# A change to a kernel

A Trainium2 kernel in Tile for eight cores. Each change is traced through the code before it is run; then its result is given, and at the end why.

## The inputs

From the reference program:

~~~python
kernel_name = 'mk_adaln_d2_jaxref_r8_0219d5'
~~~

The reference program's inputs, by name, type and shape, before any split over the cores:

~~~text
L0_attn_x: bfloat16 [8, 512, 128]
L0_attn_norm1_g: bfloat16 [128]
L0_attn_norm1_b: bfloat16 [128]
L0_attn_qkv_w: bfloat16 [384, 128]
L0_attn_proj_w: bfloat16 [128, 128]
L0_attn_proj_b: bfloat16 [128]
L0_attn_norm2_g: bfloat16 [128]
L0_attn_norm2_b: bfloat16 [128]
L0_attn_fc1_w: bfloat16 [512, 128]
L0_attn_fc1_b: bfloat16 [512]
L0_attn_fc2_w: bfloat16 [128, 512]
L0_attn_fc2_b: bfloat16 [128]
L0_ffn_Wg: bfloat16 [8, 128, 512]
L0_ffn_Wu: bfloat16 [8, 128, 512]
L0_ffn_Wd: bfloat16 [8, 512, 128]
L0_c: bfloat16 [8, 128]
L0_wmod: bfloat16 [128, 768]
L1_attn_Wqkv: bfloat16 [128, 384]
L1_attn_Wout: bfloat16 [128, 128]
L1_attn_head_scales: bfloat16 [8]
L1_attn_head_dirs: bfloat16 [8, 3]
L1_ffn_Wq: bfloat16 [16, 64, 128]
L1_ffn_Wk: bfloat16 [16, 64, 128]
L1_ffn_Wv: bfloat16 [8, 64, 128]
L1_ffn_Ws: bfloat16 [16, 8, 128]
L1_ffn_Wd: bfloat16 [16, 8, 128]
L1_ffn_Wo: bfloat16 [8, 128, 64]
L1_c: bfloat16 [8, 128]
L1_wmod: bfloat16 [128, 768]
~~~

## The kernel

This version passes the check below. Parts that the changes do not touch are left out, as marked.

~~~python
import concourse.bass as bass
import concourse.tile as tile
from concourse import mybir
dt = mybir.dt
AF = mybir.ActivationFunctionType
OP = mybir.AluOpType
AX = mybir.AxisListType
# ... lines 8 to 32 stand in the diff
            if nbig[0] % 3 == 0:
                return ps.tile(shape, dtype, name="u", tag="u", bufs=1)
            return ps.tile(shape, dtype, name="big", tag="big", bufs=2)
        def big2(shape, dtype=F32):
# ... lines 37 to 66 stand in the diff
        nc.sync.dma_start(out=aout[:], in_=ins["L1_attn_Wout"][:, :])
        hsb = S([8, 1], BF, "hsb")
        nc.sync.dma_start(out=hsb[:], in_=ins["L1_attn_head_scales"].rearrange("(a b) -> a b", b=1))
# ... lines 70 to 80 stand in the diff
        fo = S([128, 8, 64], BF, "fo")
        nc.sync.dma_start(out=fo[:], in_=ins["L1_ffn_Wo"].rearrange("e f d -> f e d"))
        moe_cm = tc.tile_pool(name="moe", bufs=1)
        moe = moe_cm.__enter__()
        Wg, Wu, Wd = [], [], []
        for e in range(8):
            g = moe.tile([128, 512], F32R, name=f"Wg{e}")
            nc.gpsimd.dma_start(out=g[:], in_=ins["L0_ffn_Wg"][e])
            u = moe.tile([128, 512], F32R, name=f"Wu{e}")
            nc.gpsimd.dma_start(out=u[:], in_=ins["L0_ffn_Wu"][e])
# ... lines 91 to 118 stand in the diff
        nc.gpsimd.affine_select(out=nm_q[:], in_=zer[:], pattern=[[-1, 128]], compare_op=OP.is_ge, fill=-1e30, base=0, channel_multiplier=1)
        nm_k = S([128, 128], BF, "nm_k")
        nc.gpsimd.affine_select(out=nm_k[:], in_=zer[:], pattern=[[1, 128]], compare_op=OP.is_ge, fill=-1e30, base=0, channel_multiplier=-1)
        sel_t = []
        for places in (((0, 16), (33, 49)), ((16, 32),), ((0, 16), (16, 32)), ((33, 49),)):
            t = S([128, 4, 2, 64], BF, "selm")
            nc.gpsimd.memset(t[:], 0.0)
            for a, b in places:
                nc.gpsimd.tensor_copy(t[:, :, :, a:b], eye_f[:].rearrange("p (c g d) -> p c g d", c=4, g=2))
# ... lines 128 to 141 stand in the diff
        scf = S([128, 2], F32, "scf")
        nc.vector.tensor_mul(scf[:], sr[:], vec[:, 10:12])
# ... lines 144 to 302 stand in the diff
        nc.vector.tensor_scalar(fog[:], fo[:], col(1, 5), None, OP.mult)
        foT = S([128, 4, 128], BF, "foT")
        tr(foT, [fog[:, 2 * i : 2 * i + 2, :].rearrange("p e d -> p (e d)") for i in range(4)])
        dirf = S([8, 3], F32, "dirf")
        nc.vector.tensor_copy(dirf[:], dirb[:])
        hsf = S([8, 1], F32, "hsf")
        nc.vector.tensor_copy(hsf[:], hsb[:])
        D = S([8, 8, 16], F32, "D")
        nc.gpsimd.memset(D[:], 0.0)
# ... lines 312 to 348 stand in the diff
        va = L([128, 4, 8, 17], dt.float16, "va")
        nc.gpsimd.memset(va[:, :, :, 16:17], 1.0)
        nc.scalar.copy(va[:, :, :, 0:16], vp[:].rearrange("p j (h d) -> p j h d", d=16))
        qst, kst = [], []
        for c in range(4):
            t = big([128, 2, 512])
            mm(t[:, 0, :], QH[:, c].rearrange("p g r -> p (g r)"), q_hi[:], start=True, stop=False)
            mm(t[:, 0, :], QL[:, c].rearrange("p g r -> p (g r)"), q_lo[:], start=False, stop=True)
            mm(t[:, 1, :], KH[:, c].rearrange("p g r -> p (g r)"), k_hi[:], start=True, stop=False)
            mm(t[:, 1, :], KL[:, c].rearrange("p g r -> p (g r)"), k_lo[:], start=False, stop=True)
            q = L([128, 512], BF, f"qst{c}")
            nc.scalar.copy(q[:], t[:, 0, :])
            k = L([128, 512], BF, f"kst{c}")
            nc.vector.tensor_scalar(k[:], t[:, 1, :], onerow[:], None, OP.add)
            qst.append(q), kst.append(k)
# ... lines 364 to 393 stand in the diff
                        mm(sp[:, g, o : o + N], k[HALF[g], kc * 128 : kc * 128 + 128], qm[HALF[g], kc * 128 : 512], start=True, stop=False, skip_group_check=True)
                    for g in range(2):
# ... lines 396 to 401 stand in the diff
                    for kc in range(qi + 1):
# ... lines 403 to 430 stand in the diff
            m1 = LR([128, 64], F32, "m1")
            nc.vector.reduce_max(m1[:], gv, AX.X)
            ism = LR([128, 64, 8], F32, "ism", bufs=1)
            nc.vector.tensor_tensor(ism[:], gv, m1[:].unsqueeze(2).to_broadcast([128, 64, 8]), OP.is_ge)
            gm2 = LR([128, 64, 8], F32, "gm2", bufs=1)
            nc.vector.scalar_tensor_tensor(gm2[:], ism[:], -1e30, gv, OP.mult, OP.add)
            m2 = LR([128, 64], F32, "m2")
            nc.vector.reduce_max(m2[:], gm2[:], AX.X)
            nc.vector.tensor_tensor(dst, gv, m2[:].unsqueeze(2).to_broadcast([128, 64, 8]), OP.is_ge)
            return gp
        selv = L([128, 64, 8], BF, "selv")
        gp = top2(0, selv[:])
        sg_ = L([128, 4, 128], F32, "sg_")
        nc.vector.tensor_scalar(sg_[:], gp[:], -80.0, None, OP.max)
        nc.scalar.activation(sg_[:], sg_[:], AF.Exp, scale=-1.0)
        nc.scalar.activation(sg_[:], sg_[:], AF.Ln, bias=eps[:, 2:3])
        nc.scalar.activation(sg_[:], sg_[:], AF.Exp, scale=-1.0)
        mix = L([128, 4, 16, 8], BF, "mix")
        nc.vector.tensor_mul(mix[:].rearrange("p j h e -> p (j h) e"), sg_[:].rearrange("p j (h e) -> p (j h) e", e=8), selv[:])
# ... lines 450 to 459 stand in the diff
        def scores(qh, c):
            for k2 in range(2):
                sp = big2([128, 2, 2, 256])
                for kk in range(2):
                    kc = 2 * k2 + kk
                    for i in range(2):
                        mm(sp[:, i, kk, :], kTf[HALF[i], c, kc * 128 : kc * 128 + 128], qTf[HALF[i], c, qh * 256 : qh * 256 + 256], start=True, stop=True)
                pt = LR([128, 2, 2, 256], BF, name="pf", tag="pf", bufs=18)
                nc.scalar.activation(pt[:], sp[:], AF.Exp)
                PF[qh, c, k2] = pt
        def vmix(j, hh, eng):
            tm = LR([128, 8, 64, 8], BF, name="tm", bufs=3)
            eng.tensor_tensor(
                tm[:],
                mix[:, j, hh * 8 : hh * 8 + 8, :].unsqueeze(2).to_broadcast([128, 8, 64, 8]),
# ... lines 475 to 505 stand in the diff
            mo2 = LR([128, 8, 4], BF, name="mo2", bufs=4)
            nc.vector.tensor_mul(mo2[:], mo[:, j, :, 4 * c4 : 4 * c4 + 4], rlf[:, j, 4 * c4 : 4 * c4 + 4].unsqueeze(1).to_broadcast([128, 8, 4]))
            to = LR([128, 8, 64, 4], BF, name="to", bufs=3)
            eng.tensor_tensor(
# ... lines 510 to 512 left out
                OP.mult,
# ... lines 514 to 526 left out
        for qh in range(2):
            u = ps.tile([128, 2, 4, 128], F32, name="u", tag="u", bufs=1)
            js = slice(2 * qh, 2 * qh + 2)
            for c4 in range(4):
                an = LR([128, 2, 64, 4], BF, name="an", bufs=3)
                for c in (2 * c4, 2 * c4 + 1):
                    av = p1([128, 2, 2, 65])
                    for i in range(2):
                        for qi in range(2):
                            for kc in range(4):
                                mm(av[:, i, qi, :], PF[qh, c, kc // 2][:, i, kc % 2, qi * 128 : qi * 128 + 128], V[:, kc, 2 * c + i, :], start=kc == 0, stop=kc == 3)
# ... lines 538 to 543 stand in the diff
                    scores(1, 2 * c4)
# ... lines 545 to 561 stand in the diff
                u = ps.tile([128, 4, 128], F32, name="u", tag="u", bufs=1)
                for c4 in range(4):
                    an = LR([128, 64, 4], BF, name="an2", tag="an", bufs=3)
                    for c in (2 * c4, 2 * c4 + 1):
                        sp = big2([128, 2, 512])
                        for i in range(2):
                            mm(sp[:, i, :], qTf[HALF[i], c, j * 128 : j * 128 + 128], kTf[HALF[i], c, :], start=True, stop=True)
                        nm = LR([128, 2], F32, name="nm")
                        nc.vector.tensor_reduce(nm[:], sp[:], AX.X, OP.max, negate=True)
# ... lines 571 to 573 left out
                        pt = big2([128, 2, 4, 128], BF)
# ... lines 575 to 586 left out
                    mix_out(u, c4 == 0, c4 == 3, an[:], j, c4, nc.vector)
                finish(u[:], j)
        every = L([128, 2, 8, 256], BF, "every")
        ov = out.rearrange("r (p j) f -> p r j f", j=4)
        with tc.collective(replica_groups=[list(range(8))], shared_outs=[every[:]], sems=2) as cc:
            incs = []
            for h in range(2):
                incs.append(cc.remote_dma_broadcast_einops(every[:, h], y[:, 2 * h : 2 * h + 2, :].rearrange("p j f -> p (j f)"), remote_sem=cc.sems[h], repeat="R p f -> S p R f"))
            for h in range(2):
# ... lines 596 to 598 stand in the diff
~~~

## The check

Each version is built for the chip and then run in the instruction-level simulator with its race detector on. The run must end, and the outputs must be finite and agree with the reference within bounds. A version can fail by a data race, a semaphore race, a deadlock, NaN or inf, wrong values, a read of memory that it has not written, or a refusal by the build. The simulator fills memory that was never written with NaN and refuses most reads of bytes that still belong to an earlier tile. Tile gives a tile its slot at its first write; tiles of one tag take their slots in the order in which the code first writes them, while other ready work may be reordered; a deadlock over slots is found when the kernel is built. The race detector takes semaphore waits and drains, with what follows from them, as order. Queue order serves between TensorE's matmuls and transposes, except in the row-tile case below; on another engine it does not order a compute instruction's write after an earlier compute instruction's read, whatever the distance. It also counts as data races, when nothing orders them, two engines on one PSUM bank and 32-partition quadrant, reads included; two matmuls from different row tiles of one tiling mode into one bank and quadrant; and two Pool instructions in which different Q7 cores both read or both write the same 16 partitions, the cores being counted from each operand's start partition. A wait on an engine's compute instruction covers its earlier compute instructions. Most reads of SBUF or PSUM bytes last written under another tensor's name are refused, padding included.

## Change 1, to the kernel above

~~~diff
--- before.py
+++ after.py
@@ -8,25 +8,29 @@
 F32, F32R, BF = dt.float32, dt.float32r, dt.bfloat16
 MESH = ("core_a", "core_b", "hbm")
 SET_EXP = "natural_log_exp_and_others"
+HALF = (slice(0, 64), slice(64, 128))
+COLS = (slice(0, 256), slice(256, 512))
 def input_shard_spec():
     return {
         "L0_attn_x": (MESH, None, None),
         "L0_c": (MESH, None),
         "L1_c": (MESH, None),
     }
-def f32(ap):
-    return ap.bitcast(F32)
 def kernel(tc, ins, outs):
     nc = tc.nc
     out = outs[0]
     PS = bass.MemoryType.PSUM
-    with tc.tile_pool(name="sb", bufs=1) as sb, tc.tile_pool(name="rot", bufs=2) as rot, tc.tile_pool(
-        name="ps", bufs=1, space=PS
-    ) as ps:
+    with tc.tile_pool(name="sb", bufs=1) as sb, tc.tile_pool(name="rot", bufs=2) as rot:
         cnt = [0]
+        ps_cm = tc.tile_pool(name="ps0", bufs=1, space=PS)
+        ps = ps_cm.__enter__()
         def S(shape, dtype=BF, name=None):
             cnt[0] += 1
             return sb.tile(shape, dtype, name=f"{name or 't'}_{cnt[0]}")
+        def b1(shape, dtype=F32):
+            return ps.tile(shape, dtype, name="b1", tag="b1", bufs=6)
+        def w1(shape, dtype=F32):
+            return ps.tile(shape, dtype, name="w1", tag="w1", bufs=2)
         nbig = [0]
         def big(shape, dtype=F32):
             nbig[0] += 1
@@ -37,30 +41,46 @@
             return ps.tile(shape, dtype, name="big", tag="big", bufs=2)
         def p1(shape, dtype=F32):
             return ps.tile(shape, dtype, name="p1", tag="p1", bufs=2)
-        p2 = p1
         mm = nc.tensor.matmul
+        nc.scalar.preload_act_table_set(SET_EXP)
+        ones_f = S([128, 128], F32, "ones_f")
+        nc.gpsimd.memset(ones_f[:], 1.0)
+        eye_f = S([128, 128], F32, "eye_f")
+        nc.gpsimd.affine_select(out=eye_f[:], in_=ones_f[:], pattern=[[-1, 128]], compare_op=OP.is_equal, fill=0.0, base=0, channel_multiplier=1)
+        eye = S([128, 128], BF, "eye")
+        nc.vector.tensor_copy(eye[:], eye_f[:])
+        mean_r = S([128, 128], F32R, "mean_r")
+        nc.vector.tensor_scalar(mean_r[:], ones_f[:], 1.0 / 128, None, OP.mult)
+        cen_r = S([128, 128], F32, "cen_r")
+        nc.vector.tensor_scalar(cen_r[:], eye_f[:], -1.0 / 128, None, OP.add)
+        eps = S([128, 3], F32, "eps")
+        nc.vector.memset(eps[:, 0:1], 1e-5)
+        nc.vector.memset(eps[:, 1:2], 1e-6)
+        nc.vector.memset(eps[:, 2:3], 1.0)
+        bd0 = S([128, 16, 8], F32, "bd0")
+        nc.gpsimd.affine_select(out=bd0[:], in_=ones_f[:].rearrange("p (g d) -> p g d", d=8), pattern=[[-8, 16], [0, 8]], compare_op=OP.is_ge, fill=0.0, base=0, channel_multiplier=1)
+        bd = S([128, 16, 8], F32, "bd")
+        nc.gpsimd.affine_select(out=bd[:], in_=bd0[:], pattern=[[8, 16], [0, 8]], compare_op=OP.is_ge, fill=0.0, base=7, channel_multiplier=-1)
+        bdf = bd[:].rearrange("p g d -> p (g d)")
         x_tok = S([128, 4, 128], BF, "x_tok")
-        nc.sync.dma_start(out=x_tok[:], in_=ins["L0_attn_x"][0].rearrange("(j p) d -> p j d", p=128))
-        rows = S([13, 128], BF, "rows")
-        for i, (nm) in enumerate(["L0_attn_norm1_g", "L0_attn_norm1_b", "L0_attn_proj_b", "L0_attn_norm2_g", "L0_attn_norm2_b", "L0_attn_fc2_b"]):
+        nc.sync.dma_start(out=x_tok[:], in_=ins["L0_attn_x"][0].rearrange("(p j) d -> p j d", j=4))
+        rows = S([12, 128], BF, "rows")
+        nc.scalar.dma_start(out=rows[10:11, :], in_=ins["L0_c"][:, :])
+        nc.scalar.dma_start(out=rows[11:12, :], in_=ins["L1_c"][:, :])
+        wmod = [S([128, 768], BF, "wmod") for _ in range(2)]
+        nc.sync.dma_start(out=wmod[0][:], in_=ins["L0_wmod"][:, :])
+        for i, nm in enumerate(["L0_attn_norm1_g", "L0_attn_norm1_b", "L0_attn_proj_b", "L0_attn_norm2_g", "L0_attn_norm2_b", "L0_attn_fc2_b"]):
             nc.scalar.dma_start(out=rows[i : i + 1, :], in_=ins[nm].rearrange("(a b) -> a b", a=1))
         nc.scalar.dma_start(out=rows[6:10, :], in_=ins["L0_attn_fc1_b"].rearrange("(a b) -> a b", a=4))
-        nc.scalar.dma_start(out=rows[10:11, :], in_=ins["L0_c"][:, :])
-        nc.scalar.dma_start(out=rows[11:12, :], in_=ins["L1_c"][:, :])
-        nc.scalar.dma_start(out=rows[12:13, :], in_=ins["L1_c"][:, :])
-        wmod = []
-        for l in range(2):
-            w = S([128, 768], BF, "wmod")
-            nc.sync.dma_start(out=w[:], in_=ins[f"L{l}_wmod"][:, :])
-            wmod.append(w)
         qkvw = S([128, 3, 128], BF, "qkvw")
-        nc.sync.dma_start(out=qkvw[:], in_=ins["L0_attn_qkv_w"].rearrange("(k p) c -> p k c", p=128))
+        nc.sync.dma_start(out=qkvw[:], in_=ins["L0_attn_qkv_w"].rearrange("(p k) c -> p k c", k=3))
         projw = S([128, 128], BF, "projw")
         nc.sync.dma_start(out=projw[:], in_=ins["L0_attn_proj_w"][:, :])
         fc1w = S([128, 4, 128], BF, "fc1w")
-        nc.sync.dma_start(out=fc1w[:], in_=ins["L0_attn_fc1_w"].rearrange("(k p) c -> p k c", p=128))
+        nc.sync.dma_start(out=fc1w[:], in_=ins["L0_attn_fc1_w"].rearrange("(p k) c -> p k c", k=4))
         fc2w = S([128, 512], BF, "fc2w")
         nc.sync.dma_start(out=fc2w[:], in_=ins["L0_attn_fc2_w"][:, :])
+        nc.sync.dma_start(out=wmod[1][:], in_=ins["L1_wmod"][:, :])
         aqkv = S([128, 384], BF, "aqkv")
         nc.sync.dma_start(out=aqkv[:], in_=ins["L1_attn_Wqkv"][:, :])
         aout = S([128, 128], BF, "aout")
@@ -70,11 +90,11 @@
         dirb = S([8, 3], BF, "dirb")
         nc.sync.dma_start(out=dirb[:], in_=ins["L1_attn_head_dirs"][:, :])
         fq = S([128, 8, 128], BF, "fq")
-        nc.sync.dma_start(out=fq[:], in_=ins["L1_ffn_Wq"].rearrange("(k h) d c -> (h d) k c", h=2))
+        nc.sync.dma_start(out=fq[:], in_=ins["L1_ffn_Wq"].rearrange("h d c -> (h d) c").rearrange("(p k) c -> p k c", k=8))
         fk = S([128, 8, 128], BF, "fk")
-        nc.sync.dma_start(out=fk[:], in_=ins["L1_ffn_Wk"].rearrange("(k h) d c -> (h d) k c", h=2))
+        nc.sync.dma_start(out=fk[:], in_=ins["L1_ffn_Wk"].rearrange("h d c -> (h d) c").rearrange("(p k) c -> p k c", k=8))
         fv = S([128, 4, 128], BF, "fv")
-        nc.sync.dma_start(out=fv[:], in_=ins["L1_ffn_Wv"].rearrange("(k h) d c -> (h d) k c", h=2))
+        nc.sync.dma_start(out=fv[:], in_=ins["L1_ffn_Wv"].rearrange("e d c -> (e d) c").rearrange("(p k) c -> p k c", k=4))
         fs = S([128, 2, 128], BF, "fs")
         nc.sync.dma_start(out=fs[:, 0, :], in_=ins["L1_ffn_Ws"].rearrange("h e c -> (h e) c"))
         nc.sync.dma_start(out=fs[:, 1, :], in_=ins["L1_ffn_Wd"].rearrange("h e c -> (h e) c"))
@@ -91,28 +111,7 @@
             d = moe.tile([128, 4, 128], F32R, name=f"Wd{e}")
             nc.gpsimd.dma_start(out=d[:], in_=ins["L0_ffn_Wd"][e].rearrange("(k p) c -> p k c", p=128))
             Wg.append(g), Wu.append(u), Wd.append(d)
-        nc.scalar.preload_act_table_set(SET_EXP)
-        ones_f = S([128, 128], F32, "ones_f")
-        nc.gpsimd.memset(ones_f[:], 1.0)
-        eye_f = S([128, 128], F32, "eye_f")
-        nc.gpsimd.affine_select(out=eye_f[:], in_=ones_f[:], pattern=[[-1, 128]], compare_op=OP.is_equal, fill=0.0, base=0, channel_multiplier=1)
-        eye = S([128, 128], BF, "eye")
-        nc.vector.tensor_copy(eye[:], eye_f[:])
         ones_b = S([128, 128], BF, "ones_b")
-        nc.vector.tensor_copy(ones_b[:], ones_f[:])
-        mean_r = S([128, 128], F32R, "mean_r")
-        nc.vector.tensor_scalar(mean_r[:], ones_f[:], 1.0 / 128, None, OP.mult)
-        cen_r = S([128, 128], F32, "cen_r")
-        nc.vector.tensor_scalar(cen_r[:], eye_f[:], -1.0 / 128, None, OP.add)
-        eps = S([128, 3], F32, "eps")
-        nc.vector.memset(eps[:, 2:3], 1.0)
-        nc.vector.memset(eps[:, 0:1], 1e-5)
-        nc.vector.memset(eps[:, 1:2], 1e-6)
-        bd0 = S([128, 16, 8], F32, "bd0")
-        nc.gpsimd.affine_select(out=bd0[:], in_=ones_f[:].rearrange("p (g d) -> p g d", d=8), pattern=[[-8, 16], [0, 8]], compare_op=OP.is_ge, fill=0.0, base=0, channel_multiplier=1)
-        bd = S([128, 16, 8], F32, "bd")
-        nc.gpsimd.affine_select(out=bd[:], in_=bd0[:], pattern=[[8, 16], [0, 8]], compare_op=OP.is_ge, fill=0.0, base=7, channel_multiplier=-1)
-        bdf = bd[:].rearrange("p g d -> p (g d)")
         zer = S([128, 128], F32, "zer")
         nc.gpsimd.memset(zer[:], 0.0)
         nm_q = S([128, 128], BF, "nm_q")
@@ -128,14 +127,21 @@
             sel_t.append(t)
         QH, QL, KH, KL = sel_t
         onerow = S([128, 1], F32, "onerow")
-        nc.vector.tensor_add(onerow[:], eye_f[:, 32:33], eye_f[:, 96:97])
-        vps = p1([128, 13], BF)
-        nc.tensor.transpose(vps[:], rows[:], eye[:13, :13])
-        vec = S([128, 13], F32, "vec")
+        nc.gpsimd.tensor_add(onerow[:], eye_f[:, 32:33], eye_f[:, 96:97])
+        x0 = moe.tile([128, 512], F32, name="x0")
+        for h in range(2):
+            xps = b1([128, 2, 128], BF)
+            for i in range(2):
+                nc.tensor.transpose(xps[:, i, :], x_tok[:, 2 * h + i, :], eye[:])
+            nc.vector.tensor_copy(x0[:, COLS[h]], xps[:].rearrange("p a b -> p (a b)"))
+        vps = w1([128, 12], BF)
+        nc.tensor.transpose(vps[:], rows[:], eye[:12, :12])
+        vec = S([128, 12], F32, "vec")
         nc.vector.tensor_copy(vec[:], vps[:])
-        g1, b1, pb, g2, b2, f2b = (vec[:, i : i + 1] for i in range(6))
+        g1, b_1, pb, g2, b_2, f2b = (vec[:, i : i + 1] for i in range(6))
         sc = S([128, 2], F32, "sc")
-        nc.scalar.activation(sc[:], vec[:, 10:12], AF.Exp, scale=-1.0)
+        nc.vector.tensor_scalar(sc[:], vec[:, 10:12], -80.0, None, OP.max)
+        nc.scalar.activation(sc[:], sc[:], AF.Exp, scale=-1.0)
         nc.vector.tensor_scalar(sc[:], sc[:], 1.0, None, OP.add)
         sr = S([128, 2], F32, "sr")
         nc.vector.reciprocal(sr[:], sc[:])
@@ -144,159 +150,168 @@
         scb = S([128, 2, 2], BF, "scb")
         nc.vector.tensor_copy(scb[:, :, 0], scf[:])
         nc.vector.tensor_sub(scb[:, :, 1], scf[:], scb[:, :, 0])
-        mps = p1([128, 2, 6, 2])
+        mods = []
         for l in range(2):
+            mps = w1([128, 6, 2])
             for j in range(6):
-                mm(mps[:, l, j, :], wmod[l][:, j * 128 : (j + 1) * 128], scb[:, l, :], start=True, stop=True)
-        mod = S([128, 2, 6], F32, "mod")
-        nc.vector.tensor_reduce(mod[:], mps[:], AX.X, OP.add)
-        modp = S([128, 2, 6], F32, "modp")
-        nc.vector.tensor_scalar(modp[:], mod[:], 1.0, None, OP.add)
-        ab = S([128, 2, 6], F32, "ab")
-        nc.scalar.activation(ab[:], mod[:], AF.Abs)
-        nc.vector.tensor_scalar(ab[:], ab[:], 0.25, None, OP.max)
-        sg = S([128, 2, 6], F32, "sg")
-        nc.vector.tensor_scalar(sg[:], mod[:], 0.0, 2.0, OP.is_ge, OP.mult)
-        nc.vector.tensor_scalar(sg[:], sg[:], -1.0, None, OP.add)
-        gat = S([128, 2, 6], F32, "gat")
-        nc.vector.tensor_mul(gat[:], sg[:], ab[:])
+                mm(mps[:, j, :], wmod[l][:, j * 128 : (j + 1) * 128], scb[:, l, :], start=True, stop=True)
+            mod = S([128, 6], F32, "mod")
+            nc.vector.tensor_reduce(mod[:], mps[:], AX.X, OP.add)
+            modp = S([128, 6], F32, "modp")
+            nc.vector.tensor_scalar(modp[:], mod[:], 1.0, None, OP.add)
+            ab = S([128, 6], F32, "ab")
+            nc.vector.tensor_scalar(ab[:], mod[:], -1.0, None, OP.mult)
+            nc.vector.tensor_tensor(ab[:], ab[:], mod[:], OP.max)
+            nc.vector.tensor_scalar(ab[:], ab[:], 0.25, None, OP.max)
+            sg = S([128, 6], F32, "sg")
+            nc.vector.tensor_scalar(sg[:], mod[:], 0.0, 2.0, OP.is_ge, OP.mult)
+            gat = S([128, 6], F32, "gat")
+            nc.vector.scalar_tensor_tensor(gat[:], sg[:], -1.0, ab[:], OP.add, OP.mult)
+            mods.append((mod, modp, gat))
         def col(l, j):
-            t = {0: mod, 1: modp, 2: gat, 3: mod, 4: modp, 5: gat}[j]
-            return t[:, l, j : j + 1]
+            return mods[l][j % 3][:, j : j + 1]
         def tr(dst, srcs, evac=None):
             n = len(srcs)
             for s in range(0, n, 8):
                 m = min(8, n - s)
-                t = p2([128, m, 128], BF)
+                t = w1([128, m, 128], BF)
                 for i in range(m):
                     nc.tensor.transpose(t[:, i, :], srcs[s + i], eye[:])
                 (evac or nc.vector.tensor_copy)(dst[:, s : s + m, :], t[:])
-        qkvT = S([128, 3, 128], F32, "qkvT")
-        tr(qkvT, [qkvw[:, i, :] for i in range(3)])
+        def tr_rows(dst, src, k, scale=None):
+            t = w1([128, k, 128], BF)
+            for i in range(k):
+                nc.tensor.transpose(t[:, i, :], src[:, i, :], eye[:])
+            dv = dst.rearrange("c (p k) -> c k p", k=k)
+            if scale is None:
+                nc.vector.tensor_copy(dv, t[:])
+            else:
+                nc.vector.tensor_scalar(dv, t[:], scale, None, OP.mult)
+        qkvT = S([128, 384], F32, "qkvT")
+        tr_rows(qkvT[:], qkvw, 3)
         projT = S([128, 1, 128], F32, "projT")
         tr(projT, [projw[:]])
         fc1T = S([128, 4, 128], F32, "fc1T")
-        tr(fc1T, [fc1w[:, i, :] for i in range(4)])
+        tr_rows(fc1T[:].rearrange("c k p -> c (k p)"), fc1w, 4)
         fc2T = S([128, 4, 128], F32, "fc2T")
         tr(fc2T, [fc2w[:, i * 128 : (i + 1) * 128] for i in range(4)])
-        def layer_norm(src_r, gain, bias, out_tile, perm=False):
-            xc = p1([128, 512])
-            mm(xc[:], cen_r[:], src_r[:], start=True, stop=True)
-            sq = rot.tile([128, 512], F32R, name="sq")
-            nc.scalar.activation(sq[:], xc[:], AF.Square)
-            var = p2([128, 512])
-            mm(var[:], mean_r[:], sq[:], start=True, stop=True)
-            lv = rot.tile([128, 512], F32, name="lv")
-            nc.scalar.activation(lv[:], var[:], AF.Ln, bias=eps[:, 0:1])
-            rs = rot.tile([128, 512], F32, name="rs")
-            nc.scalar.activation(rs[:], lv[:], AF.Exp, scale=-0.5)
-            xn = rot.tile([128, 512], F32, name="xn")
-            nc.vector.tensor_mul(xn[:], xc[:], rs[:])
-            if perm:
-                nc.vector.tensor_scalar(out_tile[:].rearrange("f j p -> f p j"), xn[:].rearrange("f (p j) -> f p j", j=4), gain, bias, OP.mult, OP.add)
-            else:
-                nc.vector.tensor_scalar(out_tile[:], xn[:], gain, bias, OP.mult, OP.add)
-        xps = p1([128, 512], BF)
-        for j in range(4):
-            nc.tensor.transpose(xps[:, j * 128 : (j + 1) * 128], x_tok[:, j, :], eye[:])
-        x0 = moe.tile([128, 512], F32, name="x0")
-        nc.vector.tensor_copy(x0[:], xps[:])
+        def layer_norm(src, gain, bias, dst, bank):
+            xc, var, rs = bank([128, 2, 256]), bank([128, 2, 256]), []
+            for h in range(2):
+                mm(xc[:, h, :], cen_r[:], src[:, COLS[h]], start=True, stop=True)
+            for h in range(2):
+                sq = rot.tile([128, 256], F32R, name="sq")
+                nc.scalar.activation(sq[:], xc[:, h, :], AF.Square)
+                mm(var[:, h, :], mean_r[:], sq[:], start=True, stop=True)
+            for h in range(2):
+                lv = rot.tile([128, 256], F32, name="lv")
+                nc.scalar.activation(lv[:], var[:, h, :], AF.Ln, bias=eps[:, 0:1])
+                r = rot.tile([128, 256], F32, name="rs")
+                last = nc.scalar.activation(r[:], lv[:], AF.Exp, scale=-0.5)
+                rs.append(r)
+            for h in range(2):
+                xn = rot.tile([128, 256], F32, name="xn")
+                nc.vector.tensor_mul(xn[:], xc[:, h, :], rs[h][:])
+                o, view = dst(h)
+                nc.vector.tensor_scalar(o, view(xn[:]), gain, bias, OP.mult, OP.add)
+            return last
+        def plain(t):
+            return lambda h: (t[:, COLS[h]], lambda a: a)
+        def preload_after(inst, table):
+            with tc.issue_after(inst.ins):
+                nc.scalar.preload_act_table_set(table)
+        f2g = S([128, 1], F32, "f2g")
+        nc.vector.tensor_mul(f2g[:], f2b, col(0, 2))
+        x0b = moe.tile([128, 512], F32, name="x0b")
         h1 = moe.tile([128, 512], F32, name="h1")
-        layer_norm(x0, col(0, 1), col(0, 0), h1)
+        layer_norm(x0, col(0, 1), col(0, 0), plain(h1), b1)
         hn = moe.tile([128, 512], F32, name="hn")
-        layer_norm(h1, g1, b1, hn)
-        qps = p1([128, 512])
-        mm(qps[:], qkvT[:, 0, :], hn[:], start=True, stop=True)
-        kv = big([128, 4, 256])
-        for j in range(4):
-            mm(kv[:, j, :], hn[:, j * 128 : (j + 1) * 128], qkvT[:, 1:3, :], start=True, stop=True)
-        ek = moe.tile([128, 4, 128], F32, name="ek")
-        nc.scalar.activation(ek[:], kv[:, :, 0:128], AF.Exp)
-        nc.vector.tensor_scalar(ek[:], ek[:], 1.0, None, OP.min)
+        layer_norm(h1, g1, b_1, plain(hn), b1)
+        nc.vector.tensor_scalar(x0b[:], x0[:], f2g[:], None, OP.add)
+        q1 = moe.tile([128, 512], F32, name="q1")
         k1 = moe.tile([128, 4, 128], F32, name="k1")
-        nc.vector.scalar_tensor_tensor(k1[:], kv[:, :, 0:128], 0.0, ek[:], OP.max, OP.add)
         v1 = moe.tile([128, 4, 129], F32, name="v1")
         nc.gpsimd.memset(v1[:, :, 128:129], 1.0)
-        nc.scalar.copy(v1[:, :, 0:128], kv[:, :, 128:256])
-        eq = moe.tile([128, 512], F32, name="eq")
-        nc.scalar.activation(eq[:], qps[:], AF.Exp)
-        nc.vector.tensor_scalar(eq[:], eq[:], 1.0, None, OP.min)
-        q1 = moe.tile([128, 512], F32, name="q1")
-        nc.vector.scalar_tensor_tensor(q1[:], qps[:], 0.0, eq[:], OP.max, OP.add)
-        kvf = p2([128, 129])
+        def elu1(dst, src, name):
+            e = moe.tile([128, 256], F32, name=name, bufs=2)
+            ev = e[:].rearrange("p (a b) -> p a b", a=src.shape[1]) if len(src.shape) == 3 else e[:]
+            nc.vector.tensor_scalar(ev, src, 0.0, None, OP.min)
+            nc.scalar.activation(e[:], e[:], AF.Exp)
+            nc.vector.scalar_tensor_tensor(dst, src, 0.0, ev, OP.max, OP.add)
+        kvs, qps = [], []
+        for h in range(2):
+            kv = b1([128, 2, 256])
+            for i in range(2):
+                j = 2 * h + i
+                mm(kv[:, i, :], hn[:, j * 128 : (j + 1) * 128], qkvT[:, 128:384], start=True, stop=True)
+            kvs.append(kv)
+        for h in range(2):
+            js = slice(2 * h, 2 * h + 2)
+            elu1(k1[:, js, :], kvs[h][:, :, 0:128], "ek")
+            nc.scalar.copy(v1[:, js, 0:128], kvs[h][:, :, 128:256])
+        for h in range(2):
+            qp = b1([128, 256])
+            mm(qp[:], qkvT[:, 0:128], hn[:, COLS[h]], start=True, stop=True)
+            qps.append(qp)
+        kvf = b1([128, 129])
         for j in range(4):
             mm(kvf[:], k1[:, j, :], v1[:, j, :], start=j == 0, stop=j == 3)
+        for h in range(2):
+            elu1(q1[:, COLS[h]], qps[h][:], "eq")
         kvb = moe.tile([128, 128], F32, name="kvb")
         nc.vector.tensor_mul(kvb[:], kvf[:, 0:128], bdf)
         ksb = moe.tile([128, 128], F32, name="ksb")
         nc.vector.tensor_scalar(ksb[:], bdf, kvf[:, 128:129], None, OP.mult)
-        den = p2([128, 512])
-        mm(den[:], ksb[:], q1[:], start=True, stop=True)
-        num = p1([128, 512])
-        mm(num[:], kvb[:], q1[:], start=True, stop=True)
-        ld = rot.tile([128, 512], F32, name="lv")
-        nc.scalar.activation(ld[:], den[:], AF.Ln, bias=eps[:, 1:2])
-        rd = rot.tile([128, 512], F32, name="rs")
-        nc.scalar.activation(rd[:], ld[:], AF.Exp, scale=-1.0)
         at = moe.tile([128, 512], F32, name="at")
-        nc.vector.tensor_mul(at[:], num[:], rd[:])
-        yps = p1([128, 512])
-        mm(yps[:], projT[:, 0, :], at[:], start=True, stop=True)
         x1 = moe.tile([128, 512], F32, name="x1")
-        nc.vector.scalar_tensor_tensor(x1[:], yps[:], pb, h1[:], OP.add, OP.add)
+        x1b = moe.tile([128, 512], F32, name="x1b")
+        den, num = [], []
+        for h in range(2):
+            t = b1([128, 256])
+            mm(t[:], ksb[:], q1[:, COLS[h]], start=True, stop=True)
+            den.append(t)
+            t = b1([128, 256])
+            mm(t[:], kvb[:], q1[:, COLS[h]], start=True, stop=True)
+            num.append(t)
+        for h in range(2):
+            ld = rot.tile([128, 256], F32, name="lv")
+            nc.scalar.activation(ld[:], den[h][:], AF.Ln, bias=eps[:, 1:2])
+            rd = rot.tile([128, 256], F32, name="rs")
+            nc.scalar.activation(rd[:], ld[:], AF.Exp, scale=-1.0)
+            nc.vector.tensor_mul(at[:, COLS[h]], num[h][:], rd[:])
+        for h in range(2):
+            t = b1([128, 256])
+            mm(t[:], projT[:, 0, :], at[:, COLS[h]], start=True, stop=True)
+            nc.vector.scalar_tensor_tensor(x1[:, COLS[h]], t[:], pb, h1[:, COLS[h]], OP.add, OP.add)
         h2 = moe.tile([128, 512], F32, name="h2")
-        layer_norm(x1, g2, b2, h2)
+        last = layer_norm(x1, g2, b_2, plain(h2), b1)
+        preload_after(last, "gelu_and_others")
+        nc.vector.scalar_tensor_tensor(x1b[:], x1[:], col(0, 2), x0b[:], OP.mult, OP.add)
         ge = moe.tile([128, 4, 512], F32, name="ge")
+        for h in range(2):
+            for i2 in range(2):
+                gp = b1([128, 2, 256])
+                for i in range(2):
+                    mm(gp[:, i, :], fc1T[:, 2 * i2 + i, :], h2[:, COLS[h]], start=True, stop=True)
+                for i in range(2):
+                    last = nc.scalar.activation(ge[:, 2 * i2 + i, COLS[h]], gp[:, i, :], AF.Gelu, bias=vec[:, 6 + 2 * i2 + i : 7 + 2 * i2 + i])
+        X1 = moe.tile([128, 512], F32, name="X1")
+        for h in range(2):
+            zp = b1([128, 256])
+            for i in range(4):
+                mm(zp[:], fc2T[:, i, :], ge[:, i, COLS[h]], start=i == 0, stop=i == 3)
+            nc.vector.scalar_tensor_tensor(X1[:, COLS[h]], zp[:], col(0, 2), x1b[:, COLS[h]], OP.mult, OP.add)
+        preload_after(last, SET_EXP)
+        fqT = S([128, 8, 128], BF, "fqT")
+        tr_rows(fqT[:].rearrange("c k p -> c (k p)"), fq, 8, 0.125)
+        fkT = S([128, 8, 128], BF, "fkT")
+        tr_rows(fkT[:].rearrange("c k p -> c (k p)"), fk, 8)
+        fvT = S([128, 64, 8], BF, "fvT")
+        t = w1([128, 4, 8, 16], BF)
         for i in range(4):
-            gp = p1([128, 512])
-            mm(gp[:], fc1T[:, i, :], h2[:], start=True, stop=True)
-            nc.scalar.activation(ge[:, i, :], gp[:], AF.Gelu, bias=vec[:, 6 + i : 7 + i])
-        zps = big([128, 512])
+            nc.tensor.transpose(t[:, i, :, :].rearrange("c e d -> c (e d)"), fv[:, i, :], eye[:])
         for i in range(4):
-            mm(zps[:], fc2T[:, i, :], ge[:, i, :], start=i == 0, stop=i == 3)
-        z1 = rot.tile([128, 512], F32, name="xn")
-        nc.vector.scalar_tensor_tensor(z1[:], zps[:], f2b, x1[:], OP.add, OP.add)
-        X1 = moe.tile([128, 512], F32, name="X1")
-        nc.vector.scalar_tensor_tensor(X1[:], z1[:], col(0, 2), x0[:], OP.mult, OP.add)
-        nc.scalar.preload_act_table_set(SET_EXP)
-        hm = moe.tile([128, 512], F32R, name="hm")
-        layer_norm(X1, col(0, 4), col(0, 3), hm)
-        acc = p1([128, 512])
-        acs = []
-        def down(n):
-            mm(acc[:], Wd[n // 4][:, n % 4, :], acs[n][:], start=n == 0, stop=n == 31)
-        for n in range(32):
-            e, fc = n // 4, n % 4 * 128
-            gu = big([128, 2, 512])
-            mm(gu[:, 0, :], Wg[e][:, fc : fc + 128], hm[:], start=True, stop=True)
-            mm(gu[:, 1, :], Wu[e][:, fc : fc + 128], hm[:], start=True, stop=True)
-            if n >= 2:
-                down(n - 2)
-            sl = moe.tile([128, 512], F32, name="sl", bufs=3)
-            nc.scalar.activation(sl[:], gu[:, 0, :], AF.Silu)
-            ac = moe.tile([128, 512], F32R, name="ac", bufs=4)
-            nc.vector.tensor_mul(ac[:], gu[:, 1, :], sl[:])
-            acs.append(ac)
-        down(30)
-        down(31)
-        X2 = S([128, 512], F32, "X2")
-        nc.vector.scalar_tensor_tensor(X2[:], acc[:], col(0, 5), X1[:], OP.mult, OP.add)
-        moe_cm.__exit__(None, None, None)
-        l1_cm = tc.tile_pool(name="l1a", bufs=1, reuse_waits="tile")
-        l1 = l1_cm.__enter__()
-        def L(shape, dtype, name):
-            return l1.tile(shape, dtype, name=name)
-        def LR(shape, dtype, name, tag=None, bufs=2):
-            return l1.tile(shape, dtype, name=name, tag=tag or name, bufs=bufs)
-        fqT = S([128, 8, 128], BF, "fqT")
-        tr(fqT, [fq[:, i, :] for i in range(8)], evac=lambda o, i: nc.vector.tensor_scalar(o, i, 0.125, None, OP.mult))
-        fkT = S([128, 8, 128], BF, "fkT")
-        tr(fkT, [fk[:, i, :] for i in range(8)])
-        fvT = S([128, 64, 8], BF, "fvT")
-        t = p2([128, 4, 128], BF)
-        for i in range(4):
-            nc.tensor.transpose(t[:, i, :], fv[:, i, :], eye[:])
-        nc.vector.tensor_copy(fvT[:], t[:].rearrange("p k (h d) -> p d (k h)", h=2))
+            nc.vector.tensor_copy(fvT[:, i::4, :], t[:, i].rearrange("c e d -> c d e"))
         fsT = S([128, 2, 128], F32, "fsT")
         tr(fsT, [fs[:, i, :] for i in range(2)])
         fog = S([128, 8, 64], BF, "fog")
@@ -312,37 +327,68 @@
         nc.vector.tensor_mul(D[:, :, 0:3], eye_f[0:8, 0:8].unsqueeze(2).to_broadcast([8, 8, 3]), dirf[:].unsqueeze(1).to_broadcast([8, 8, 3]))
         hD = S([8, 8, 16], F32, "hD")
         nc.vector.tensor_scalar(hD[:], D[:], hsf[:], None, OP.mult)
-        gm = p1([128, 128])
+        gm = w1([128, 128])
         mm(gm[:], D[:].rearrange("p a b -> p (a b)"), hD[:].rearrange("p a b -> p (a b)"), start=True, stop=True)
         M = S([128, 128], F32, "M")
         nc.vector.scalar_tensor_tensor(M[:], eye_f[:], 0.25, gm[:], OP.mult, OP.add)
-        wqT_ps = p2([128, 128], BF)
+        wqT_ps = w1([128, 128], BF)
         nc.tensor.transpose(wqT_ps[:], aqkv[:, 0:128], eye[:])
         wqT = S([128, 128], F32, "wqT")
         nc.vector.tensor_copy(wqT[:], wqT_ps[:])
-        wq2 = p1([128, 128])
+        wq2 = w1([128, 128])
         mm(wq2[:], wqT[:], M[:], start=True, stop=True)
         Wq2 = S([128, 128], F32, "Wq2")
         nc.vector.tensor_copy(Wq2[:], wq2[:])
-        nc.scalar.preload_act_table_set(SET_EXP)
         wkv = S([128, 256], F32, "wkv")
         nc.vector.tensor_copy(wkv[:], aqkv[:, 128:384])
         aoutf = S([128, 128], F32, "aoutf")
         nc.vector.tensor_copy(aoutf[:], aout[:])
+        hm = moe.tile([128, 512], F32R, name="hm")
+        last = layer_norm(X1, col(0, 4), col(0, 3), plain(hm), b1)
+        preload_after(last, "silu_and_others")
+        ps_cm.__exit__(None, None, None)
+        ps_cm = tc.tile_pool(name="ps", bufs=1, space=PS, reuse_waits="tile")
+        ps = ps_cm.__enter__()
+        acc = p1([128, 512])
+        acs = []
+        def down(n):
+            mm(acc[:], Wd[n // 4][:, n % 4, :], acs[n][:], start=n == 0, stop=n == 31)
+        for n in range(32):
+            e, fc = n // 4, n % 4 * 128
+            gu = big([128, 2, 512])
+            mm(gu[:, 0, :], Wg[e][:, fc : fc + 128], hm[:], start=True, stop=True)
+            mm(gu[:, 1, :], Wu[e][:, fc : fc + 128], hm[:], start=True, stop=True)
+            if n >= 2:
+                down(n - 2)
+            sl = moe.tile([128, 512], F32, name="sl", bufs=3)
+            last = nc.scalar.activation(sl[:], gu[:, 0, :], AF.Silu)
+            ac = moe.tile([128, 512], F32R, name="ac", bufs=4)
+            nc.vector.tensor_mul(ac[:], gu[:, 1, :], sl[:])
+            acs.append(ac)
+        down(30)
+        down(31)
+        preload_after(last, SET_EXP)
+        X2 = S([128, 512], F32, "X2")
+        for h in range(2):
+            ps_ = slice(64 * h, 64 * h + 64)
+            nat = lambda a: a.rearrange("f (j p) -> f p j", j=4)[:, ps_, :]
+            nc.vector.scalar_tensor_tensor(X2[:, COLS[h]].rearrange("f (p j) -> f p j", j=4), nat(acc[:]), col(0, 5), nat(X1[:]), OP.mult, OP.add)
+        moe_cm.__exit__(None, None, None)
+        l1_cm = tc.tile_pool(name="l1a", bufs=1, reuse_waits="tile")
+        l1 = l1_cm.__enter__()
+        def L(shape, dtype, name):
+            return l1.tile(shape, dtype, name=name)
+        def LR(shape, dtype, name, tag=None, bufs=2):
+            return l1.tile(shape, dtype, name=name, tag=tag or name, bufs=bufs)
         ha = S([128, 512], F32, "ha")
-        layer_norm(X2, col(1, 1), col(1, 0), ha)
-        qp = p1([128, 512])
-        mm(qp[:], Wq2[:], ha[:], start=True, stop=True)
-        kp = p1([128, 512])
-        mm(kp[:], wkv[:, 0:128], ha[:], start=True, stop=True)
-        def split(src, name):
-            hi = L([128, 512], BF, name + "h")
-            nc.scalar.copy(hi[:], src[:])
-            lo = L([128, 512], BF, name + "l")
-            nc.vector.tensor_sub(lo[:], src[:], hi[:])
-            return hi, lo
-        q_hi, q_lo = split(qp, "q")
-        k_hi, k_lo = split(kp, "k")
+        layer_norm(X2, col(1, 1), col(1, 0), plain(ha), p1)
+        qk = big([128, 2, 512])
+        q_hi, q_lo, k_hi, k_lo = (L([128, 512], BF, nm) for nm in ("q_hi", "q_lo", "k_hi", "k_lo"))
+        for h in range(2):
+            for i, (w, hi, lo) in enumerate(((Wq2[:], q_hi, q_lo), (wkv[:, 0:128], k_hi, k_lo))):
+                mm(qk[:, i, COLS[h]], w, ha[:, COLS[h]], start=True, stop=True)
+                nc.scalar.copy(hi[:, COLS[h]], qk[:, i, COLS[h]])
+                nc.vector.tensor_sub(lo[:, COLS[h]], qk[:, i, COLS[h]], hi[:, COLS[h]])
         vp = p1([128, 4, 128])
         for j in range(4):
             mm(vp[:, j, :], ha[:, j * 128 : (j + 1) * 128], wkv[:, 128:256], start=True, stop=True)
@@ -364,30 +410,31 @@
         att = L([128, 4, 8, 16], F32, "att")
         Z = L([128, 4, 4, 128], BF, "Z")
         nc.gpsimd.memset(Z[:], 0.0)
-        HALF = (slice(0, 64), slice(64, 128))
-        for c in range(4):
+        qms, Ps = {}, {}
+        def row_max(c):
             q, k = qst[c], kst[c]
-            def smax(sp, qi, o):
-                N = 128 * (qi + 1)
-                for g in range(2):
-                    mm(sp[:, g, o : o + N], q[HALF[g], qi * 128 : N], k[HALF[g], 0:N], start=True, stop=False, skip_group_check=True)
-                for g in range(2):
-                    mm(sp[:, g, o + qi * 128 : o + N], eye[:], nm_q[:], start=False, stop=True, skip_group_check=True)
-                nc.vector.tensor_reduce(Z[:, c, qi, 32::64], sp[:, :, o : o + N], AX.X, OP.max, negate=True)
             for group in (((3, 0),), ((2, 0), (0, 384)), ((1, 0),)):
                 sp = big([128, 2, 512])
                 for qi, o in group:
-                    smax(sp, qi, o)
+                    N = 128 * (qi + 1)
+                    for g in range(2):
+                        mm(sp[:, g, o : o + N], q[HALF[g], qi * 128 : N], k[HALF[g], 0:N], start=True, stop=False, skip_group_check=True)
+                    for g in range(2):
+                        mm(sp[:, g, o + qi * 128 : o + N], eye[:], nm_q[:], start=False, stop=True, skip_group_check=True)
+                    nc.vector.tensor_reduce(Z[:, c, qi, 32::64], sp[:, :, o : o + N], AX.X, OP.max, negate=True)
             tp = p1([128, 4, 128], BF)
             for qi in range(4):
                 nc.tensor.transpose(tp[:, qi, :], Z[:, c, qi, :], eye[:])
-            qm = LR([128, 512], BF, name="qm", bufs=3)
+            qm = LR([128, 512], BF, "qm", bufs=3)
             nc.vector.tensor_add(qm[:], q[:], tp[:].rearrange("p a b -> p (a b)"))
+            qms[c] = qm
+        def probs(c):
+            k, qm = kst[c], qms[c]
             P = [None] * 4
             for group in (((0, 0),), ((1, 0), (3, 384)), ((2, 0),)):
                 sp = big([128, 2, 512])
                 w = sum(512 - 128 * kc for kc, o in group)
-                pt = LR([128, 2, 512], BF, name=f"pa{group[0][0]}", tag=f"pa{group[0][0]}")
+                pt = LR([128, 2, 512], BF, f"pa{group[0][0]}")
                 for kc, o in group:
                     N = 512 - 128 * kc
                     for g in range(2):
@@ -396,6 +443,9 @@
                         mm(sp[:, g, o : o + 128], eye[:], nm_k[:], start=False, stop=True, skip_group_check=True)
                     P[kc] = (pt, o)
                 nc.scalar.activation(pt[:, :, 0:w], sp[:, :, 0:w], AF.Exp)
+            Ps[c] = P
+        def weigh(c):
+            P = Ps[c]
             op_ = p1([128, 2, 4, 17])
             for g in range(2):
                 for qi in range(4):
@@ -403,28 +453,36 @@
                         pt, o = P[kc]
                         o += (qi - kc) * 128
                         mm(op_[:, g, qi, :], pt[:, g, o : o + 128], va[:, kc, 2 * c + g, :], start=kc == 0, stop=kc == qi)
-            rl = LR([128, 2, 4], F32, name="rl", bufs=4)
+            rl = LR([128, 2, 4], F32, "rl", bufs=4)
             nc.vector.reciprocal(rl[:], op_[:, :, :, 16])
             nc.vector.tensor_mul(att[:, :, 2 * c : 2 * c + 2, :].rearrange("p j h d -> p h j d"), op_[:, :, :, 0:16], rl[:].unsqueeze(3).to_broadcast([128, 2, 4, 16]))
-        tps = p2([128, 512])
-        for j in range(4):
-            nc.tensor.transpose(tps[:, j * 128 : (j + 1) * 128], att[:, j, :, :].rearrange("p h d -> p (h d)"), eye_f[:])
-        aT = L([128, 512], F32, "aT")
-        nc.vector.tensor_copy(aT[:], tps[:])
-        op2 = p1([128, 512])
-        mm(op2[:], aoutf[:], aT[:], start=True, stop=True)
+        row_max(0)
+        for c in range(4):
+            if c < 3:
+                row_max(c + 1)
+            probs(c)
+            weigh(c)
+        aT = S([128, 512], F32, "aT")
         X3 = S([128, 512], F32, "X3")
-        nc.vector.scalar_tensor_tensor(X3[:], op2[:], col(1, 2), X2[:], OP.mult, OP.add)
+        for h in range(2):
+            tps = p1([128, 256])
+            for i in range(2):
+                nc.tensor.transpose(tps[:, i * 128 : (i + 1) * 128], att[:, 2 * h + i, :, :].rearrange("p h d -> p (h d)"), eye_f[:])
+            nc.scalar.copy(aT[:, COLS[h]], tps[:])
+        for h in range(2):
+            op2 = p1([128, 256])
+            mm(op2[:], aoutf[:], aT[:, COLS[h]], start=True, stop=True)
+            nc.vector.scalar_tensor_tensor(X3[:, COLS[h]], op2[:], col(1, 2), X2[:, COLS[h]], OP.mult, OP.add)
         l1_cm.__exit__(None, None, None)
         l1_cm = tc.tile_pool(name="l1", bufs=1, reuse_waits="tile")
         l1 = l1_cm.__enter__()
         hr = L([128, 4, 128], F32, "hr")
-        layer_norm(X3, col(1, 4), col(1, 3), hr, perm=True)
+        layer_norm(X3, col(1, 4), col(1, 3), lambda h: (hr[:, :, HALF[h]].rearrange("f j p -> f p j"), lambda a: a.rearrange("f (p j) -> f p j", j=4)), p1)
         hb = L([128, 4, 128], BF, "hb")
         nc.vector.tensor_copy(hb[:], hr[:])
         hbf = hb[:].rearrange("p j t -> p (j t)")
         def top2(i, dst):
-            gp = big([128, 4, 128])
+            gp = big2([128, 4, 128])
             for j in range(4):
                 mm(gp[:, j, :], hr[:, j, :], fsT[:, i, :], start=True, stop=True)
             gv = gp[:].rearrange("p j (g e) -> p (j g) e", e=8)
@@ -450,10 +508,6 @@
         pv = L([128, 4, 512], BF, "pv")
         V = L([128, 4, 16, 65], BF, "V")
         nc.gpsimd.memset(V[:, :, :, 64:65], 1.0)
-        for j in range(4):
-            pp = p1([128, 512])
-            mm(pp[:], hb[:, j, :], fvT[:].rearrange("p d e -> p (d e)"), start=True, stop=True)
-            nc.scalar.copy(pv[:, j, :], pp[:])
         qTf = L([128, 8, 512], BF, "qTf")
         kTf = L([128, 8, 512], BF, "kTf")
         PF = {}
@@ -475,31 +529,43 @@
                 pv[:, j, :].rearrange("p (d e) -> p d e", e=8).unsqueeze(1).to_broadcast([128, 8, 64, 8]),
                 OP.mult,
             )
+            return tm
+        def vsum(j, hh, tm):
             vs = p1([128, 8, 64])
             for e in range(8):
                 mm(vs[:], eye[:], tm[:].rearrange("p h d e -> p e (h d)")[:, e, :], start=e == 0, stop=e == 7)
             nc.scalar.copy(V[:, j, hh * 8 : hh * 8 + 8, 0:64], vs[:])
         def project(c):
-            a = p1([128, 512])
-            mm(a[:], fqT[:, c, :], hbf, start=True, stop=True)
-            nc.scalar.copy(qTf[:, c, :], a[:])
-            b = p1([128, 512])
-            mm(b[:], fkT[:, c, :], hbf, start=True, stop=True)
-            nc.vector.tensor_copy(kTf[:, c, :], b[:])
-        vmix(0, 0, nc.vector)
-        vmix(3, 1, nc.gpsimd)
-        project(0)
-        project(1)
+            t = ps.tile([128, 2, 512], F32, name="u", tag="u", bufs=1)
+            mm(t[:, 0, :], fqT[:, c, :], hbf, start=True, stop=True)
+            mm(t[:, 1, :], fkT[:, c, :], hbf, start=True, stop=True)
+            nc.scalar.copy(qTf[:, c, :], t[:, 0, :])
+            if c < 4:
+                nc.scalar.copy(kTf[:, c, :], t[:, 1, :])
+            else:
+                nc.vector.tensor_copy(kTf[:, c, :], t[:, 1, :])
+        for j in range(4):
+            pp = p1([128, 512])
+            mm(pp[:], hb[:, j, :], fvT[:].rearrange("p d e -> p (d e)"), start=True, stop=True)
+            nc.scalar.copy(pv[:, j, :], pp[:])
         mo = L([128, 4, 8, 16], BF, "mo")
-        order = [(0, 1), (1, 0), (1, 1), (2, 0), (2, 1), (3, 0)]
-        for c in range(8):
-            scores(0, c)
-            if c + 2 < 8:
-                project(c + 2)
-            if c < 6:
-                vmix(*order[c], nc.vector if c != 4 else nc.gpsimd)
-            if c == 5:
+        for c in range(3):
+            project(c)
+        for hh in range(2):
+            pool_tm = vmix(3, hh, nc.gpsimd)
+            for j in range(3):
+                vsum(j, hh, vmix(j, hh, nc.vector))
+                if hh == 0:
+                    scores(0, j)
+                    project(j + 3)
+            if hh == 0:
+                project(6)
+                project(7)
+                scores(0, 3)
                 top2(1, mo[:].rearrange("p j e h -> p j h e"))
+            vsum(3, hh, pool_tm)
+            scores(0, 4 + 2 * hh)
+            scores(0, 5 + 2 * hh)
         rlf = L([128, 4, 16], F32, "rlf")
         y = L([128, 4, 128], BF, "y")
         def mix_out(u, first, last, an, j, c4, eng):
@@ -538,6 +604,18 @@
                     nc.vector.reciprocal(rlf[:, js, 2 * c : 2 * c + 2].rearrange("p q i -> p i q"), av[:, :, :, 64])
                     o = 2 * (c % 2)
                     nc.scalar.copy(an[:, :, :, o : o + 2].rearrange("p q d i -> p i q d"), av[:, :, :, 0:64])
+                if qh == 1 and c4 == 3:
+                    okf = L([128, 64], F32, "okf")
+                    rlv = rlf[:].rearrange("p a b -> p (a b)")
+                    nc.vector.tensor_scalar(okf[:], rlv, 1e-30, None, OP.is_ge)
+                    okc = L([128, 1], F32, "okc")
+                    oks = L([128, 64], F32, "oks")
+                    nc.vector.scalar_tensor_tensor(oks[:], rlv, 1e25, okf[:], OP.is_le, OP.mult)
+                    nc.vector.reduce_sum(okc[:], oks[:], AX.X)
+                    okp = p1([128, 1])
+                    mm(okp[:], ones_f[:], okc[:], start=True, stop=True)
+                    flag = L([1, 1], dt.int32, "flag")
+                    nc.vector.tensor_copy(flag[:], okp[0:1, :])
                 for qi in range(2):
                     mix_out(u[:, qi], c4 == 0, c4 == 3, an[:, qi], 2 * qh + qi, c4, nc.gpsimd if qi and c4 in (0, 2) else nc.vector)
                 if qh == 0:
@@ -545,17 +623,6 @@
                     scores(1, 2 * c4 + 1)
             for qi in range(2):
                 finish(u[:, qi], 2 * qh + qi)
-        okf = L([128, 64], F32, "okf")
-        rlv = rlf[:].rearrange("p a b -> p (a b)")
-        nc.vector.tensor_scalar(okf[:], rlv, 1e-30, None, OP.is_ge)
-        okc = L([128, 1], F32, "okc")
-        oks = L([128, 64], F32, "oks")
-        nc.vector.scalar_tensor_tensor(oks[:], rlv, 1e25, okf[:], OP.is_le, OP.mult)
-        nc.vector.reduce_sum(okc[:], oks[:], AX.X)
-        okp = p1([128, 1])
-        mm(okp[:], ones_f[:], okc[:], start=True, stop=True)
-        flag = L([1, 1], dt.int32, "flag")
-        nc.vector.tensor_copy(flag[:], okp[0:1, :])
         safe = nc.values_load(flag[:], min_val=0, max_val=8192)
         with tc.If(safe < 8192):
             for j in range(4):
@@ -596,3 +663,4 @@
                 cc.wait_inc(cc.sems[h], incs[h], acquire=[every[:, h]])
                 (nc.sync, nc.scalar)[h].dma_start(out=ov[:, :, 2 * h : 2 * h + 2, :], in_=every[:, h].rearrange("p r (j f) -> p r j f", f=128))
         l1_cm.__exit__(None, None, None)
+        ps_cm.__exit__(None, None, None)
~~~

### Trace

1. Hunks in order.
 - Header: adds `HALF` and `COLS`, drops `f32`, opens PSUM pool `ps0`, adds tags `b1` (6) and `w1` (2), drops `p2`.
 - Setup: constants move up. `rows` is 12 high, `wmod[1]` loads later, and `x_tok`, `qkvw`, `fc1w`, `fq`, `fk`, `fv` load as `(p k)`. The write of `ones_b` goes.
 - Layer 0: modulation per layer, `tr_rows`, two-half `layer_norm`, `elu1`, folded residual, table preloads. Weight prep moves ahead of the MoE.
 - PSUM pool `ps` opens before the MoE, and `X2` un-permutes tokens.
 - Layer 1: `qk` in one `big`; `row_max`, `probs`, `weigh` pipelined; `aT` in `S`; `top2` on `big2`; `project` on `u`; `vmix` and `vsum` split; flag block moved into the loop.

2. Space. `ps0`: 6 `b1` + 2 `w1` = 8 banks; the largest tile of either tag is 2 KiB ([128,2,256] fp32, [128,8,128] bf16). `ps`: `big` 2 × 2 banks, `u` 2, `p1` 2, again 8. `project`'s [128,2,512] and the later [128,2,4,128] are both 4 KiB, so `u` does not grow. In SBUF `rot` shrinks by about 8 KiB while `aT` adds 2 KiB to `sb`.

3. Do closures follow the pool change? `b1`, `w1`, `p1`, `big` all read the kernel's variable `ps`, rebound at `ps = ps_cm.__enter__()`. `b1` and `w1` are last used for `hm` and weight prep, before the rebind; later norms pass `p1`. `ps0` closes while `moe` is open, but one is PSUM and the other SBUF; no printed line shows a stack rule across spaces.

4. Token order. `x_tok[p, j]` is token 4p+j, so `x0` column 128j+p is token 4p+j. Layer 0 sums over all tokens in `kvf`, and everything else is per column, so order is free there. For `X2`, `nat` maps (j p) to p j; h=0 takes p 0..63 into columns 0..255, column 4p+j, token 4p+j; h=1 takes p 64..127. Natural order is restored before the causal scores. For `hr`, h=1 holds tokens 256..511, viewed as 64 by 4, into `hr[:, :, 64:128]`: the shapes match and the result equals the old `perm` path.

5. Weight order. `qkvw[p,k]` is row 3p+k, and `tr_rows` writes t[:,k,p] to column 3p+k; `qkvT[:, 0:128]` is therefore q and `128:384` k and v. `fc1T` uses row 4p+k and `fqT` row 8p+k; block c of `fqT` is rows 128c onward, heads 2c and 2c+1 as before. For `fvT`, row 64e+d = 4p+i gives p = 16e + d//4 and i = d%4. t[:,i,e,dd] lands at `fvT[:, i::4, :]`, position d = 4dd+i, e. That is [128,16,8] on both sides.

6. Modulation. `col(l, j)` with j%3 gives mod, modp, gat, mod, modp, gat, the old table. `gat` is (2·[mod≥0] − 1)·max(|mod|, 0.25), unchanged. `X1` is zp·g + x1·g + x0 + f2b·g, the old formula distributed. `elu1` gives exp(min(x,0)) + max(x,0), equal to the old min(exp,1) form. Each of its vector instructions has one PSUM tensor.

7. Matmul groups sharing banks. In `xc`, half 1 starts after half 0's single matmul has finished its group, so cleared bits cost nothing: the Trainium skill says `first_mm` clears bits and not data. `kv`, `gp`, `var`, `qk` are the same. `zp` is one four-step group in its own tile. TensorE writes `var[:,1]` beside ScalarE reading `var[:,0]` in one bank: does anything order them? Tile serialises any same-bank pair of two engines within a tensor, so the collision the skill describes for one bank and quadrant cannot occur. ScalarE reading `kvs` v columns beside VectorE is covered likewise.

8. Slot cycles. `b1`: norm tiles take two at a time. Then two kv, two qp, and `kvf` make five; `den`/`num` add four, whose first writes need `q1` and `ksb` or `kvb`, products of those earlier tiles, and whose slots come free from readers written earlier. A norm's `xc` waits only for its own `var`, and the two fit in six slots; no other holder waits for a later `b1`. `w1` tiles each evacuate directly. `rs` holds two of two slots until both `xn` are formed, and the next `rs` comes later.

9. `ps` slots. `acc` holds one `p1` while `xc` takes the other; `var` needs `acc` freed, and `X2`, which `xc` already reads, frees it. Attention's `p1` order is tp0, tp1, op0, tp2, op1 onward; tp2 waits on `row_max(2)`, never on op1. `qm` has 3 slots and at most two are live across stages.

10. `tm` has 3 slots: `pool_tm`, j=0, j=1; j=2 takes j=0's after `vsum(0,0)`, whose readers precede it in code. In hh=1 the pool tile takes a slot freed by `vsum(1,0)`. `vsum(3,0)` depends on the Pool product alone.

11. `project` and `scores`. Projects run 0,1,2, then 3,4,5, then 6,7. Scores run 0,1,2, then 3, then 4,5 at the end of hh=0 and 6,7 at the end of hh=1. Each c is projected first. That is 16 `pf` tiles of 18; in the main loop c4=0 frees four by `av` before `scores(1,1)` needs more. All V rows j=0..3, both halves, are written before `av`.

12. The flag block runs at qh=1, c4=3 after both c (6 and 7), so `rlf` rows 2:4 have all 16 heads, and rows 0:2 came from qh=0. Nothing is read unwritten, and `values_load` still follows it.

13. Table preloads: after the first, `issue_after` pins each behind the last Exp, Gelu or Silu on ScalarE. The skill has the back end loading a table before any activation that needs one, so a displaced preload costs time only.

14. Is `ones_b` read? Its tile is still declared, without a write. No printed line reads it; likewise no printed line uses `p2` or `f32`. Lines 510-512, 514-526, 571-573 and 575-586 are left out and cannot settle it.

15. `rows[:]` at 12 rows: rows 0..5, 6..9, 10, 11 all get DMAs, and `eye[:12, :12]` matches. `onerow` on Pool reads `eye_f` from SBUF partition 0, the same cores as its writer.

16. Weighing: no fault follows from printed lines. The riskiest new access is the token un-permutation into `X2`, closed by `nat(acc[:])` against `"f (p j) -> f p j"`. What is left is the hidden lines' use of removed names and pool closing order. The forecast is a pass.

Verdict before the run: it passes the check (chance of passing: 76 in 100).

### Result

The version passed the check.

## Why change 1 passed

A near version deadlocked:

~~~text
concourse.bass_interp.DeadlockException: Deadlock detected!
Tile p1_894 (needed by I-895, InstMatmult from kernel.py::209) is waiting for a slot of tag 'p1' (without tag= or offset=, a tile's tag is its name) of pool 'ps' (bufs=2); all of that tag's slots are held by p1_888, p1_890.
If the tiles on a line above must be live at the same time, raise bufs= for their tag or give some of them another tag.
Core 0, ins I-899, InstMatmult from kernel.py::209 deadlocked waiting for instruction I-895, InstMatmult from kernel.py::209 to start in instruction I-899
[cut]
~~~

From that version to this one:

~~~diff
--- before.py
+++ after.py
@@ -197,19 +197,14 @@
         tr(fc2T, [fc2w[:, i * 128 : (i + 1) * 128] for i in range(4)])
         def layer_norm(src, gain, bias, dst, bank):
-            xc, rs = [], []
+            xc, var, rs = bank([128, 2, 256]), bank([128, 2, 256]), []
             for h in range(2):
-                t = bank([128, 256])
-                mm(t[:], cen_r[:], src[:, COLS[h]], start=True, stop=True)
-                xc.append(t)
-            var = []
+                mm(xc[:, h, :], cen_r[:], src[:, COLS[h]], start=True, stop=True)
             for h in range(2):
                 sq = rot.tile([128, 256], F32R, name="sq")
-                nc.scalar.activation(sq[:], xc[h][:], AF.Square)
-                t = bank([128, 256])
-                mm(t[:], mean_r[:], sq[:], start=True, stop=True)
-                var.append(t)
+                nc.scalar.activation(sq[:], xc[:, h, :], AF.Square)
+                mm(var[:, h, :], mean_r[:], sq[:], start=True, stop=True)
             for h in range(2):
                 lv = rot.tile([128, 256], F32, name="lv")
-                nc.scalar.activation(lv[:], var[h][:], AF.Ln, bias=eps[:, 0:1])
+                nc.scalar.activation(lv[:], var[:, h, :], AF.Ln, bias=eps[:, 0:1])
                 r = rot.tile([128, 256], F32, name="rs")
                 last = nc.scalar.activation(r[:], lv[:], AF.Exp, scale=-0.5)
@@ -217,5 +212,5 @@
             for h in range(2):
                 xn = rot.tile([128, 256], F32, name="xn")
-                nc.vector.tensor_mul(xn[:], xc[h][:], rs[h][:])
+                nc.vector.tensor_mul(xn[:], xc[:, h, :], rs[h][:])
                 o, view = dst(h)
                 nc.vector.tensor_scalar(o, view(xn[:]), gain, bias, OP.mult, OP.add)
~~~

The easiest place to break is `layer_norm` when it is called with `p1`, the tag that has `bufs=2`, as in `layer_norm(X2, col(1, 1), col(1, 0), plain(ha), p1)`. Each call needs centred values of both halves to survive until `tensor_mul(xn[:], xc[:, h, :], rs[h][:])`, and that multiply needs the variance first.

In this version `xc, var, rs = bank([128, 2, 256]), bank([128, 2, 256]), []` puts both halves in one 2 KiB tile, so a call takes exactly two `p1` slots, one for `xc` and one for `var`. The halves are written into `xc[:, h, :]` and `var[:, h, :]`.

The near version called `bank([128, 256])` once per half. Two centred tiles filled both slots, and the first variance tile was a third. Its message fits: `p1_894` waits for a slot while `p1_888, p1_890` hold them. Counted from the header of the diff, line 209 of that version is `mm(t[:], mean_r[:], sq[:], start=True, stop=True)`, so `p1_894` is a variance tile; tiles of one tag are first written in code order, so the holders are the two centred tiles written just before it. Their last readers come after the variance, so neither slot could ever be freed. The rule comes from the message: a tag needs at least as many slots as it has tiles that must be live at the same time. The first norm of that version ran on `b1` with six slots, where four tiles fit.

The two halves now share a bank; Tile orders accesses to it by two different engines because the halves lie in one tensor, and the two matmuls into it keep TensorE's queue order.

The trace in hindsight. The forecast was right. Step 9 decided it: "`acc` holds one `p1` while `xc` takes the other; `var` needs `acc` freed, and `X2`, which `xc` already reads, frees it". That counts two slots for the norm itself and shows that `acc` is read out before both halves of `xc` can be computed, and that nothing in the norm holds it back. Step 8's "norm tiles take two at a time" is the same count for `b1`.



Step 3's closing on stack order across spaces, step 13's table loads and step 14's left-out lines were inferences; the pass settles in the simulator that pool closing order, the unwritten `ones_b` and the removed names do no harm. Step 7's bank ordering was also borne out in the simulator; on a chip it is not run.

To carry over. When a helper is split into halves and takes its PSUM tiles from a pool passed as an argument, count the tiles live until the last reader against the smallest `bufs` of any tag it is called with.
